# Semaphores for the start-up constant loads, and the start-up synchronisation around them, in a raw multi-engine DLRM/CIN tower

A Trainium2 kernel in raw Bass, reviewed for correctness before it was run.

## The reference

~~~python
import numpy as np
import jax
import jax.numpy as jnp
def _softmax(x, axis=-1):
    return jax.nn.softmax(x, axis=axis)
def _gelu(x):
    return jax.nn.gelu(x, approximate=True)
def _silu(x):
    return jax.nn.silu(x)
def _sigmoid(x):
    return jax.nn.sigmoid(x)
def _layernorm(x, axis=-1, eps=1e-05):
    m = jnp.mean(x, axis=axis, keepdims=True)
    v = jnp.var(x, axis=axis, keepdims=True)
    return (x - m) / jnp.sqrt(v + eps)
def _scatter_add(tgt, idx, src, axis=0):
    return tgt.at[idx].add(src)
def _segment_sum(src, seg, n):
    return jax.ops.segment_sum(src, seg, n)
kernel_name = 'mk_dlrm_tower_d1_rec_r8_466c62'
def setup_inputs(seed: int=0):
    np.random.seed(seed)
    _w = jnp.asarray
    def _rec_inputs():
        import jax
        import jax.numpy as jnp
        _tk = jax.random.key(seed)
        dense_ctx = jax.random.normal(jax.random.fold_in(_tk, 190), (512, 16), jnp.float32)
        ids = jnp.stack([jax.random.randint(jax.random.fold_in(_tk, 200 + f), (512,), 0, v, jnp.int32) for f, v in enumerate([125000, 125000, 125000, 1000, 12500, 12500, 1250, 12500, 1250, 1000, 1000, 1000, 12500, 1250, 1250, 1250, 1000, 12500, 12500, 12500, 1250, 1250, 1250, 1250, 1000, 1250, 1250, 1000, 1000, 1250, 1250, 1250])], axis=1)
        tbl_0 = 0.05 * jax.random.normal(jax.random.fold_in(_tk, 500 + 0), (125000, 64), jnp.float32)
        tbl_1 = 0.05 * jax.random.normal(jax.random.fold_in(_tk, 500 + 1), (125000, 64), jnp.float32)
        tbl_2 = 0.05 * jax.random.normal(jax.random.fold_in(_tk, 500 + 2), (125000, 64), jnp.float32)
        tbl_3 = 0.05 * jax.random.normal(jax.random.fold_in(_tk, 500 + 3), (1000, 64), jnp.float32)
        tbl_4 = 0.05 * jax.random.normal(jax.random.fold_in(_tk, 500 + 4), (12500, 64), jnp.float32)
        tbl_5 = 0.05 * jax.random.normal(jax.random.fold_in(_tk, 500 + 5), (12500, 64), jnp.float32)
        tbl_6 = 0.05 * jax.random.normal(jax.random.fold_in(_tk, 500 + 6), (1250, 64), jnp.float32)
        tbl_7 = 0.05 * jax.random.normal(jax.random.fold_in(_tk, 500 + 7), (12500, 64), jnp.float32)
        tbl_8 = 0.05 * jax.random.normal(jax.random.fold_in(_tk, 500 + 8), (1250, 64), jnp.float32)
        tbl_9 = 0.05 * jax.random.normal(jax.random.fold_in(_tk, 500 + 9), (1000, 64), jnp.float32)
        tbl_10 = 0.05 * jax.random.normal(jax.random.fold_in(_tk, 500 + 10), (1000, 64), jnp.float32)
        tbl_11 = 0.05 * jax.random.normal(jax.random.fold_in(_tk, 500 + 11), (1000, 64), jnp.float32)
        tbl_12 = 0.05 * jax.random.normal(jax.random.fold_in(_tk, 500 + 12), (12500, 64), jnp.float32)
        tbl_13 = 0.05 * jax.random.normal(jax.random.fold_in(_tk, 500 + 13), (1250, 64), jnp.float32)
        tbl_14 = 0.05 * jax.random.normal(jax.random.fold_in(_tk, 500 + 14), (1250, 64), jnp.float32)
        tbl_15 = 0.05 * jax.random.normal(jax.random.fold_in(_tk, 500 + 15), (1250, 64), jnp.float32)
        tbl_16 = 0.05 * jax.random.normal(jax.random.fold_in(_tk, 500 + 16), (1000, 64), jnp.float32)
        tbl_17 = 0.05 * jax.random.normal(jax.random.fold_in(_tk, 500 + 17), (12500, 64), jnp.float32)
        tbl_18 = 0.05 * jax.random.normal(jax.random.fold_in(_tk, 500 + 18), (12500, 64), jnp.float32)
        tbl_19 = 0.05 * jax.random.normal(jax.random.fold_in(_tk, 500 + 19), (12500, 64), jnp.float32)
        tbl_20 = 0.05 * jax.random.normal(jax.random.fold_in(_tk, 500 + 20), (1250, 64), jnp.float32)
        tbl_21 = 0.05 * jax.random.normal(jax.random.fold_in(_tk, 500 + 21), (1250, 64), jnp.float32)
        tbl_22 = 0.05 * jax.random.normal(jax.random.fold_in(_tk, 500 + 22), (1250, 64), jnp.float32)
        tbl_23 = 0.05 * jax.random.normal(jax.random.fold_in(_tk, 500 + 23), (1250, 64), jnp.float32)
        tbl_24 = 0.05 * jax.random.normal(jax.random.fold_in(_tk, 500 + 24), (1000, 64), jnp.float32)
        tbl_25 = 0.05 * jax.random.normal(jax.random.fold_in(_tk, 500 + 25), (1250, 64), jnp.float32)
        tbl_26 = 0.05 * jax.random.normal(jax.random.fold_in(_tk, 500 + 26), (1250, 64), jnp.float32)
        tbl_27 = 0.05 * jax.random.normal(jax.random.fold_in(_tk, 500 + 27), (1000, 64), jnp.float32)
        tbl_28 = 0.05 * jax.random.normal(jax.random.fold_in(_tk, 500 + 28), (1000, 64), jnp.float32)
        tbl_29 = 0.05 * jax.random.normal(jax.random.fold_in(_tk, 500 + 29), (1250, 64), jnp.float32)
        tbl_30 = 0.05 * jax.random.normal(jax.random.fold_in(_tk, 500 + 30), (1250, 64), jnp.float32)
        tbl_31 = 0.05 * jax.random.normal(jax.random.fold_in(_tk, 500 + 31), (1250, 64), jnp.float32)
        _rk = jax.random.fold_in(_tk, 7)
        W_top1 = 0.0693375 * jax.random.normal(jax.random.fold_in(_tk, 801), (208, 512), jnp.float32)
        W_top2 = 0.0441942 * jax.random.normal(jax.random.fold_in(_tk, 802), (512, 256), jnp.float32)
        W_top3 = 0.0625 * jax.random.normal(jax.random.fold_in(_tk, 803), (256, 1), jnp.float32)
        b_top1 = jnp.zeros((512,), jnp.float32)
        b_top2 = jnp.zeros((256,), jnp.float32)
        return (dense_ctx, ids, tbl_0, tbl_1, tbl_2, tbl_3, tbl_4, tbl_5, tbl_6, tbl_7, tbl_8, tbl_9, tbl_10, tbl_11, tbl_12, tbl_13, tbl_14, tbl_15, tbl_16, tbl_17, tbl_18, tbl_19, tbl_20, tbl_21, tbl_22, tbl_23, tbl_24, tbl_25, tbl_26, tbl_27, tbl_28, tbl_29, tbl_30, tbl_31, W_top1, b_top1, W_top2, b_top2, W_top3)
    dense_ctx, ids, tbl_0, tbl_1, tbl_2, tbl_3, tbl_4, tbl_5, tbl_6, tbl_7, tbl_8, tbl_9, tbl_10, tbl_11, tbl_12, tbl_13, tbl_14, tbl_15, tbl_16, tbl_17, tbl_18, tbl_19, tbl_20, tbl_21, tbl_22, tbl_23, tbl_24, tbl_25, tbl_26, tbl_27, tbl_28, tbl_29, tbl_30, tbl_31, W_top1, b_top1, W_top2, b_top2, W_top3 = _rec_inputs()
    def _L0_rec_setup():
        import jax, jax.numpy as jnp
        import numpy as np
        FIELD = 32
        DIM = 64
        LAYER_SIZE = (128, 128)
        def _cin(x, weights, biases):
            B, F, D = x.shape
            hidden = x
            finals = []
            n_layers = len(weights)
            for i, (w, b) in enumerate(zip(weights, biases)):
                size = w.shape[0]
                z = jnp.einsum('bhd,bfd->bhfd', hidden, x).reshape(B, hidden.shape[1] * F, D)
                y = jnp.einsum('bcd,oc->bod', z, w) + b[None, :, None]
                y = jax.nn.relu(y)
                if i != n_layers - 1:
                    hidden, direct = (y[:, :size // 2, :], y[:, size // 2:, :])
                else:
                    direct = y
                finals.append(direct)
            return jnp.concatenate(finals, axis=1).sum(-1)
        key = jax.random.key(seed)
        ks = jax.random.split(key, 5)
        B = 512
        x = jax.random.normal(ks[0], (B, FIELD, DIM), dtype=jnp.float32)
        field_nums = [FIELD]
        params = {}
        for i, size in enumerate(LAYER_SIZE):
            in_ch = field_nums[-1] * field_nums[0]
            fan = 1.0 / np.sqrt(in_ch)
            params[f'w{i}'] = jax.random.uniform(ks[1 + 2 * i % 4], (size, in_ch), minval=-fan, maxval=fan, dtype=jnp.float32)
            params[f'b{i}'] = jax.random.uniform(ks[2 + 2 * i % 4], (size,), minval=-fan, maxval=fan, dtype=jnp.float32)
            field_nums.append(size // 2)
        return {'cin_inputs': x, 'w0': params['w0'], 'b0': params['b0'], 'w1': params['w1'], 'b1': params['b1']}
    _L0_rec_all = _L0_rec_setup()
    _L0_rec_in = {k: v for k, v in _L0_rec_all.items() if k in ('w0', 'b0', 'w1', 'b1')}
    del _L0_rec_all
    return {'dense_ctx': dense_ctx, 'ids': ids, 'tbl_0': tbl_0, 'tbl_1': tbl_1, 'tbl_2': tbl_2, 'tbl_3': tbl_3, 'tbl_4': tbl_4, 'tbl_5': tbl_5, 'tbl_6': tbl_6, 'tbl_7': tbl_7, 'tbl_8': tbl_8, 'tbl_9': tbl_9, 'tbl_10': tbl_10, 'tbl_11': tbl_11, 'tbl_12': tbl_12, 'tbl_13': tbl_13, 'tbl_14': tbl_14, 'tbl_15': tbl_15, 'tbl_16': tbl_16, 'tbl_17': tbl_17, 'tbl_18': tbl_18, 'tbl_19': tbl_19, 'tbl_20': tbl_20, 'tbl_21': tbl_21, 'tbl_22': tbl_22, 'tbl_23': tbl_23, 'tbl_24': tbl_24, 'tbl_25': tbl_25, 'tbl_26': tbl_26, 'tbl_27': tbl_27, 'tbl_28': tbl_28, 'tbl_29': tbl_29, 'tbl_30': tbl_30, 'tbl_31': tbl_31, 'W_top1': W_top1, 'b_top1': b_top1, 'W_top2': W_top2, 'b_top2': b_top2, 'W_top3': W_top3, 'L0_rec_w0': _L0_rec_in['w0'], 'L0_rec_b0': _L0_rec_in['b0'], 'L0_rec_w1': _L0_rec_in['w1'], 'L0_rec_b1': _L0_rec_in['b1']}
def reference(dense_ctx, ids, tbl_0, tbl_1, tbl_2, tbl_3, tbl_4, tbl_5, tbl_6, tbl_7, tbl_8, tbl_9, tbl_10, tbl_11, tbl_12, tbl_13, tbl_14, tbl_15, tbl_16, tbl_17, tbl_18, tbl_19, tbl_20, tbl_21, tbl_22, tbl_23, tbl_24, tbl_25, tbl_26, tbl_27, tbl_28, tbl_29, tbl_30, tbl_31, W_top1, b_top1, W_top2, b_top2, W_top3, L0_rec_w0, L0_rec_b0, L0_rec_w1, L0_rec_b1):
    import jax
    import jax.numpy as jnp
    def _L0_rec_ref(cin_inputs, w0, b0, w1, b1):
        import jax, jax.numpy as jnp
        import numpy as np
        FIELD = 32
        DIM = 64
        LAYER_SIZE = (128, 128)
        def _cin(x, weights, biases):
            B, F, D = x.shape
            hidden = x
            finals = []
            n_layers = len(weights)
            for i, (w, b) in enumerate(zip(weights, biases)):
                size = w.shape[0]
                z = jnp.einsum('bhd,bfd->bhfd', hidden, x).reshape(B, hidden.shape[1] * F, D)
                y = jnp.einsum('bcd,oc->bod', z, w) + b[None, :, None]
                y = jax.nn.relu(y)
                if i != n_layers - 1:
                    hidden, direct = (y[:, :size // 2, :], y[:, size // 2:, :])
                else:
                    direct = y
                finals.append(direct)
            return jnp.concatenate(finals, axis=1).sum(-1)
        return _cin(cin_inputs, [w0, w1], [b0, b1])
    e = jnp.stack([tbl_0[ids[:, 0]], tbl_1[ids[:, 1]], tbl_2[ids[:, 2]], tbl_3[ids[:, 3]], tbl_4[ids[:, 4]], tbl_5[ids[:, 5]], tbl_6[ids[:, 6]], tbl_7[ids[:, 7]], tbl_8[ids[:, 8]], tbl_9[ids[:, 9]], tbl_10[ids[:, 10]], tbl_11[ids[:, 11]], tbl_12[ids[:, 12]], tbl_13[ids[:, 13]], tbl_14[ids[:, 14]], tbl_15[ids[:, 15]], tbl_16[ids[:, 16]], tbl_17[ids[:, 17]], tbl_18[ids[:, 18]], tbl_19[ids[:, 19]], tbl_20[ids[:, 20]], tbl_21[ids[:, 21]], tbl_22[ids[:, 22]], tbl_23[ids[:, 23]], tbl_24[ids[:, 24]], tbl_25[ids[:, 25]], tbl_26[ids[:, 26]], tbl_27[ids[:, 27]], tbl_28[ids[:, 28]], tbl_29[ids[:, 29]], tbl_30[ids[:, 30]], tbl_31[ids[:, 31]]], axis=1)
    z = _L0_rec_ref(e, L0_rec_w0, L0_rec_b0, L0_rec_w1, L0_rec_b1)
    z = z.reshape(z.shape[0], -1)
    h = jnp.concatenate([z, dense_ctx], axis=1)
    h = jnp.maximum(h @ W_top1 + b_top1, 0.0)
    h = jnp.maximum(h @ W_top2 + b_top2, 0.0)
    y = h @ W_top3
    return y
_drawn_inputs = setup_inputs
def setup_inputs(seed=0):
    import zlib
    import numpy as np
    out = dict(_drawn_inputs(seed))
    spreads = {'b_top1': (0.0, 0.418), 'b_top2': (0.0, 0.1)}
    factors = {'tbl_0': 8.0,
     'tbl_1': 8.0,
     'tbl_2': 8.0,
     'tbl_3': 8.0,
     'tbl_4': 8.0,
     'tbl_5': 8.0,
     'tbl_6': 8.0,
     'tbl_7': 8.0,
     'tbl_8': 8.0,
     'tbl_9': 8.0,
     'tbl_10': 8.0,
     'tbl_11': 8.0,
     'tbl_12': 8.0,
     'tbl_13': 8.0,
     'tbl_14': 8.0,
     'tbl_15': 8.0,
     'tbl_16': 8.0,
     'tbl_17': 8.0,
     'tbl_18': 8.0,
     'tbl_19': 8.0,
     'tbl_20': 8.0,
     'tbl_21': 8.0,
     'tbl_22': 8.0,
     'tbl_23': 8.0,
     'tbl_24': 8.0,
     'tbl_25': 8.0,
     'tbl_26': 8.0,
     'tbl_27': 8.0,
     'tbl_28': 8.0,
     'tbl_29': 8.0,
     'tbl_30': 8.0,
     'tbl_31': 8.0,
     'L0_rec_w1': 6.603}
    for name, (base, spread) in spreads.items():
        noise = np.random.default_rng([zlib.crc32(name.encode()), seed]).standard_normal(out[name].shape)
        drawn = base * np.exp(spread * noise) if base else spread * noise
        out[name] = jnp.asarray(drawn.astype(out[name].dtype))
    for name, factor in factors.items():
        out[name] = (out[name] * factor).astype(out[name].dtype)
    return out
~~~

## The kernel before

This version failed with a semaphore race:

~~~text
SemaphoreRace: Activation (I-2281) waits for semaphore $101 consts_in >= 16, which can be met by SP (I-53) (incremented it to 16) and also by SP (I-58) (incremented it to 48): on hardware the wait may pass after either.
~~~

~~~python
from contextlib import ExitStack
import concourse.bass as bass
from concourse import mybir
import numpy as np
F32 = mybir.dt.float32
F32R = mybir.dt.float32r
I32 = mybir.dt.int32
ALU = mybir.AluOpType
ACT = mybir.ActivationFunctionType
AX_X = mybir.AxisListType.X
P = 128
B, F, D = 512, 32, 64
H = 64
NC = B // P
NS = 8
N = NS * D
G = B // NS
GC = P // NS
T = 4
LAST = G - 1
REPEATS = 2
LAYER_2 = "ACBD"
HALF = dict(A=0, C=0, B=1, D=1)
SWAP = dict(A=0, C=1, B=0, D=1)
ZF, ZS = 5, 3
def mode(unit):
    name, g = unit
    if name in "PD" or unit == ("A", 0):
        return "F"
    if g == LAST and name != "A":
        return "F" if name == "B" else "V"
    if name == "A" and g < 11 and g % 2:
        return "F"
    if name == "C" and g < 11:
        return "P" if g % 2 else "V"
    if name == "C" and g < 43:
        return "V" if g % 3 == 0 else "P"
    return "P"
FIRST_BATCHES = [(0, 0, 12), (0, 12, 12), (0, 24, 6), (0, 30, 2)]
PER_PERIOD = [[3] * 10 + [2], [2] * 16, [2] * 16]
LATER_BATCHES = [(c, sum(PER_PERIOD[c - 1][:i]), n) for c in range(1, NC) for i, n in enumerate(PER_PERIOD[c - 1])]
BATCHES = FIRST_BATCHES + LATER_BATCHES
BATCH_SEMS = 4
STORES = [sum(min(m, REPEATS) for b, _, m in BATCHES if b == c) for c in range(NC)]
def gathered_count(n):
    return 16 * sum(BATCHES[i][2] for i in range(n % BATCH_SEMS, n + 1, BATCH_SEMS))
def batch_of(g):
    return len(FIRST_BATCHES) + g if g < len(LATER_BATCHES) else None
def period(g):
    if g < 0:
        return [("P", 0)]
    return [u for u in [("A", g), ("P", g + 1), ("C", g), ("B", g), ("D", g)] if u[1] < G]
UNITS = [u for g in range(-1, G) for u in period(g)]
WHOLE = [u for u in UNITS if mode(u) == "F"]
SPLIT = [u for u in UNITS if mode(u) != "F"]
LOW = {m: [u for u in SPLIT if mode(u) == m] for m in "PV"}
NTH = {u: i + 1 for i, u in enumerate(UNITS)}
NTH_WHOLE = {u: i + 1 for i, u in enumerate(WHOLE)}
NTH_SPLIT = {u: i + 1 for i, u in enumerate(SPLIT)}
NTH_LOW = {u: i + 1 for m in "PV" for i, u in enumerate(LOW[m])}
WHOLE_NAMES = "PABD"
SPLIT_NAMES = "ACB"
def slot(u):
    return (NTH[u] - 1) % ZF
def split_slot(u):
    return (NTH_SPLIT[u] - 1) % ZS
def closing(g):
    if mode(("B", g)) != "F":
        return ("B", g)
    return ("C", g) if mode(("C", g)) != "F" else ("D", g)
def view(t, offset, dims, partitions=P):
    whole = t[:]
    return bass.AP(tensor=whole.tensor, offset=offset, ap=[[whole.ap[0][0], partitions]] + [list(d) for d in dims])
def dlrm_tower(nc, dense_ctx, ids, tables, W_top1, b_top1, W_top2, b_top2, W_top3, w0, b0, w1, b1,
               eye, out):
    with ExitStack() as ctx:
        def sb(name, shape, dt=F32):
            return ctx.enter_context(nc.sbuf_tensor(name, shape, dt))
        def ps(name, shape):
            return ctx.enter_context(nc.psum_tensor(name, shape, F32))
        def sem(name):
            return ctx.enter_context(nc.semaphore(name))
        emb = sb("emb", [P, 2, F, D])
        idx = sb("idx", [P, NC, F], I32)
        wh = sb("wh", [P, len(SPLIT_NAMES), T, P], F32R)
        wl = sb("wl", [P, len(SPLIT_NAMES), T, P], F32R)
        wf = sb("wf", [P, len(WHOLE_NAMES), T, P])
        wSf = sb("wSf", [P, P])
        wS = sb("wS", [P, P], F32R)
        ident = sb("ident", [P, P])
        bias0 = sb("bias0", [P, 1])
        bias1 = sb("bias1", [P, 1])
        xs = sb("xs", [P, 3 * T + 2, N])
        zf = sb("zf", [P, ZF, T, N])
        zh = sb("zh", [P, ZS, T, N], F32R)
        zl = sb("zl", [P, ZS, T, N], F32R)
        zS = sb("zS", [P, N], F32R)
        x32 = sb("x32", [F, N])
        x0_first = sb("x0_first", [P, N])
        turns = sb("turns", [F, 2 * F])
        spreads = sb("spreads", [F, T + 2, P])
        zd = sb("zd", [P, B])
        zsum2 = sb("zsum2", [P, B])
        wt1a = sb("wt1a", [P, B])
        wt1b = sb("wt1b", [P, B])
        wt2 = sb("wt2", [P, 4, 256])
        wt3 = sb("wt3", [P, 2])
        bt1 = sb("bt1", [P, 4])
        bt2 = sb("bt2", [P, 2])
        dense = sb("dense", [P, NC, 16])
        xd = [xs[:, 0:T], xs[:, T:2 * T]]
        xe = xs[:, 2 * T:3 * T]
        x0 = xs[:, 3 * T]
        xt = xs[:, 3 * T + 1]
        xs_flat = xs[:].rearrange("p t n -> p (t n)")
        w0_twice = xs_flat[:, 0:2048]
        w0_ext = xs_flat[:, 2048:4096]
        w1_nat = xs_flat[:, 4096:6144]
        zf_flat = zf[:].rearrange("p a t n -> p (a t n)")
        w1_ext = zf_flat[:, 0:4096]
        sym = zf_flat[:, 4096:4096 + 512]
        sym16 = zf_flat[:, 4608:4608 + 128]
        w1_rot = zf_flat[:, 5120:5120 + 2048]
        emb_flat = emb[:].rearrange("p c f d -> p (c f d)")
        act1 = emb_flat[:, 0:2048].rearrange("p (m n) -> p m n", m=4)
        act2 = emb_flat[:, 2048:3072].rearrange("p (m n) -> p m n", m=2)
        yrow = emb_flat[0:1, 3072:3584]
        py1 = ps("py1", [P, 2, N])
        py2 = ps("py2", [P, 2, N])
        hid = ps("hid", [P, 2, N])
        px0 = ps("px0", [P, N])
        pzS = ps("pzS", [P, N])
        banks = [py1[:, 0], py2[:, 0], py2[:, 1], hid[:, 0], hid[:, 1]]
        top1 = [hid[:, 0], hid[:, 1], px0[:], py1[:, 0]]
        top2 = [pzS[:], py1[:, 1]]
        xd_first = [py2[:, 0], py2[:, 1], hid[:, 0], hid[:, 1]]
        xt_first = py1[:, 1]
        x_dram = nc.dram_tensor("x_dram", [NC, REPEATS * F, P * D], F32, kind="Internal")
        ids_in, consts_in, top_in = sem("ids_in"), sem("consts_in"), sem("top_in")
        w0_in, w1_in = sem("w0_in"), sem("w1_in")
        gathered = [sem("gathered%d" % i) for i in range(BATCH_SEMS)]
        x_stored = [sem("x_stored%d" % c) for c in range(NC)]
        cleared, w0_doubled, w1_doubled, w_turned = sem("cleared"), sem("w0_doubled"), sem("w1_doubled"), sem("w_turned")
        w_high, w_low, s_low, dense_turned = sem("w_high"), sem("w_low"), sem("s_low"), sem("dense_turned")
        x0_in, xt_in, xe_in = sem("x0_in"), sem("xt_in"), sem("xe_in")
        xd_in = [sem("xd_in0"), sem("xd_in1")]
        x0_ready = sem("x0_ready")
        turns_ready, x32_in, x_spread = sem("turns_ready"), sem("x32_in"), sem("x_spread")
        x0_first_ready, first_tiles = sem("x0_first_ready"), sem("first_tiles")
        mult, hi, used_whole, used_split = sem("mult"), sem("hi"), sem("used_whole"), sem("used_split")
        lo = dict(V=sem("lo_v"), P=sem("lo_p"))
        s_mult, s_hi, s_lo = sem("s_mult"), sem("s_hi"), sem("s_lo")
        y1_ready, straight, swapped = sem("y1_ready"), sem("straight"), sem("swapped")
        dir1_ready, dir2_ready = sem("dir1_ready"), sem("dir2_ready")
        sum1_done, sum2_done = sem("sum1_done"), sem("sum2_done")
        top_mm, top_act = sem("top_mm"), sem("top_act")
        y_ready, y_out = sem("y_ready"), sem("y_out")
        def need_low(eng, u):
            eng.wait_ge(lo[mode(u)], NTH_LOW[u])
        def need_used(eng, u):
            if mode(u) == "F":
                eng.wait_ge(used_whole, NTH_WHOLE[u])
            else:
                eng.wait_ge(used_split, NTH_SPLIT[u])
        block = ctx.enter_context(nc.Block())
        @block.sync
        def _(sp):
            sp.dma_start(idx[:], ids.rearrange("(c p) f -> p c f", p=P)).then_inc(ids_in, 16)
            sp.dma_start(ident[:], eye).then_inc(consts_in, 16)
            sp.dma_start(w0_twice[:, 0:1024], w0).then_inc(w0_in, 16)
            sp.dma_start(w0_twice[:, 1024:2048], w0).then_inc(w0_in, 16)
            sp.dma_start(w1_nat, w1).then_inc(w1_in, 16)
            sp.dma_start(bias0[:], b0.rearrange("(p a) -> p a", a=1)).then_inc(consts_in, 16)
            sp.dma_start(bias1[:], b1.rearrange("(p a) -> p a", a=1)).then_inc(consts_in, 16)
            sp.dma_start(wt1a[H:P, :], W_top1[0:H, :]).then_inc(top_in, 16)
            sp.dma_start(wt1b[:], W_top1[H:H + P, :]).then_inc(top_in, 16)
            sp.dma_start(wt2[:], W_top2.rearrange("(k p) n -> p k n", p=P)).then_inc(top_in, 16)
            sp.dma_start(wt3[:], W_top3.rearrange("(k p) n -> p (k n)", p=P), allow_slow_non_contiguous=True).then_inc(top_in, 16)
            sp.dma_start(bt1[:], b_top1.rearrange("(k p) -> p k", p=P), allow_slow_non_contiguous=True).then_inc(top_in, 16)
            sp.dma_start(bt2[:], b_top2.rearrange("(k p) -> p k", p=P), allow_slow_non_contiguous=True).then_inc(top_in, 16)
            sp.dma_start(dense[:], dense_ctx.rearrange("(c p) n -> p c n", p=P)).then_inc(top_in, 16)
            sp.wait_ge(cleared, 2)
            sp.dma_start(wt1a[0:16, :], W_top1[H + P:H + P + 16, :]).then_inc(top_in, 16)
            def store_batch(n):
                c, f, m = BATCHES[n]
                sp.wait_ge(gathered[n % BATCH_SEMS], gathered_count(n))
                if m < REPEATS:
                    for i in range(m):
                        dst = x_dram[c, f + i:f + i + 1, :]
                        sp.dma_start(bass.AP(tensor=dst.tensor, offset=dst.offset, ap=[[D, P], [F * P * D, REPEATS], [1, D]]),
                                     view(emb, (c % 2 * F + f + i) * D, [[0, REPEATS], [1, D]])).then_inc(x_stored[c], 16)
                else:
                    for i in range(REPEATS):
                        dst = x_dram[c, i * F + f:i * F + f + 1, :]
                        sp.dma_start(bass.AP(tensor=dst.tensor, offset=dst.offset, ap=[[D, P], [P * D, m], [1, D]]),
                                     emb[:, c % 2, f:f + m, :]).then_inc(x_stored[c], 16)
            def rows(k, r):
                return x_dram[k // GC, r:r + 1, N * (k % GC):N * (k % GC) + N]
            def run_of_rows(k, r):
                src = rows(k, r)
                return bass.AP(tensor=src.tensor, offset=src.offset, ap=[[P * D, F], [1, N]])
            def load_x0(k):
                if k % GC == 0:
                    sp.wait_ge(x_stored[k // GC], 16 * STORES[k // GC])
                if k >= 2:
                    sp.wait_ge(x0_ready, k - 1)
                for j in range(4):
                    sp.dma_start(x0[F * j:F * j + F], run_of_rows(k, 0)).then_inc(x0_in, 16)
            def load_xt(k):
                if k >= 2:
                    sp.wait_ge(s_mult, k)
                for j in range(4):
                    sp.dma_start(xt[F * j:F * j + F], run_of_rows(k, 16)).then_inc(xt_in, 16)
            def block_rows(k, j, t):
                src = rows(k, 4 * t + j)
                return bass.AP(tensor=src.tensor, offset=src.offset, ap=[[P * D, F], [4 * P * D, T], [1, N]])
            def load_xd(k):
                if k >= 2:
                    sp.wait_ge(mult, NTH["C", k - 2])
                for j in (0, 2, 1, 3):
                    sp.dma_start(xd[k % 2][F * j:F * j + F], block_rows(k, j, 0)).then_inc(xd_in[k % 2], 16)
            def load_xe(k):
                if k >= 1:
                    sp.wait_ge(mult, NTH["D", k - 1])
                for j in (0, 2, 1, 3):
                    sp.dma_start(xe[F * j:F * j + F], block_rows(k, j, T)).then_inc(xe_in, 16)
            for n in range(len(FIRST_BATCHES)):
                store_batch(n)
            sp.wait_ge(w_turned, 6)
            sp.wait_ge(x_stored[0], 16 * STORES[0])
            load_xd(0)
            load_x0(1)
            load_xd(1)
            load_xt(1)
            load_xe(0)
            load_x0(2)
            for g in range(G):
                if g + 2 < G:
                    load_xt(g + 2)
                if g + 3 < G:
                    load_x0(g + 3)
                if g + 2 < G:
                    load_xd(g + 2)
                if g >= 1 and batch_of(g - 1) is not None:
                    store_batch(batch_of(g - 1))
                if g + 1 < G:
                    load_xe(g + 1)
            sp.wait_ge(y_ready, 1)
            sp.dma_start(out.rearrange("b a -> a b"), yrow).then_inc(y_out, 16)
            sp.wait_ge(y_out, 16)
        @block.gpsimd
        def _(pool):
            pool.wait_ge(ids_in, 16)
            def gather(n, i):
                c, first, m = BATCHES[n]
                if i >= m:
                    return
                f = first + i
                if i == 0 and c >= 2:
                    pool.wait_ge(x_stored[c - 2], 16 * STORES[c - 2])
                if i == 0 and n >= BATCH_SEMS:
                    pool.wait_ge(gathered[n % BATCH_SEMS], gathered_count(n - BATCH_SEMS))
                pool.indirect_dma_start(
                    out=emb[:, c % 2, f, :], out_offset=None, in_=tables[f],
                    in_offset=bass.IndirectOffsetOnAxis(ap=idx[:, c, f:f + 1], axis=0),
                ).then_inc(gathered[n % BATCH_SEMS], 16)
            def low(u):
                if mode(u) != "P":
                    return
                s, q = slot(u), split_slot(u)
                pool.wait_ge(hi, NTH_SPLIT[u])
                pool.tensor_tensor(zl[:, q], zf[:, s], zh[:, q].bitcast(F32), ALU.subtract).then_inc(lo["P"], 1)
            for n, (_, _, m) in enumerate(FIRST_BATCHES):
                for i in range(m):
                    gather(n, i)
            for g in range(G):
                n = batch_of(g)
                low(("A", g))
                if n is not None:
                    gather(n, 0)
                low(("C", g))
                if n is not None:
                    gather(n, 1)
                low(("B", g))
                if n is not None:
                    gather(n, 2)
        @block.scalar
        def _(act):
            act.wait_ge(consts_in, 16)
            act.activation(turns[:].rearrange("p (a f) -> p a f", a=2), view(ident, 0, [[0, 2], [1, F]], F), ACT.Copy).then_inc(turns_ready, 1)
            act.wait_ge(turns_ready, 1)
            for n, (first, step) in enumerate([(0, 0)] + [(4 * t, 1) for t in range(T)] + [(16, 0)]):
                act.activation(spreads[:, n].rearrange("p (j i) -> p j i", i=F), view(turns, first, [[step, 4], [1, F]], F),
                               ACT.Copy).then_inc(turns_ready, 1)
            act.wait_ge(w1_in, 16)
            act.activation(w1_ext.rearrange("p (h a f) -> p h a f", a=2, f=F),
                           w1_nat.rearrange("p (h a f) -> p h a f", a=1, f=F)
                           .to_broadcast([P, H, 2, F]), ACT.Copy).then_inc(w1_doubled, 1)
            act.wait_ge(w1_doubled, 1)
            for half in range(2):
                for swap in range(2):
                    for u in range(2):
                        group = w1_rot[:, 512 * (2 * half + swap):512 * (2 * half + swap) + 512]
                        act.activation(group.rearrange("p (s u i) -> p s u i", u=2, i=F)[:, :, u],
                                       view(zf, F * (u ^ swap) * 2 * F + 16 * half + u, [[2, 8], [2 * F + 1, F]]),
                                       ACT.Copy).then_inc(w1_doubled, 1)
            for b, name in enumerate("PACBD"):
                act.wait_ge(w_turned, b + 1)
                if name in WHOLE_NAMES:
                    act.activation(wf[:, WHOLE_NAMES.index(name)].rearrange("p t n -> p (t n)"), banks[b], ACT.Copy).then_inc(w_high, 1)
                if name in SPLIT_NAMES:
                    act.activation(wh[:, SPLIT_NAMES.index(name)].rearrange("p t n -> p (t n)"), banks[b], ACT.Copy).then_inc(w_high, 1)
            act.wait_ge(w_turned, 6)
            act.activation(wS[:], pzS[:, 0:P], ACT.Copy).then_inc(w_high, 1)
            act.activation(wSf[:], pzS[:, 0:P], ACT.Copy).then_inc(w_high, 1)
            act.wait_ge(consts_in, 48)
            def load_x32(n):
                c, f, m = BATCHES[n]
                act.wait_ge(gathered[n % BATCH_SEMS], gathered_count(n))
                if m < NS:
                    for i in range(f, f + m):
                        act.dma_start(x32[i:i + 1, :], emb[0:NS, c, i, :]).then_inc(x32_in, 16)
                else:
                    for b in range(NS):
                        act.dma_start(x32[f:f + m, D * b:D * b + D], emb[b:b + 1, c, f:f + m, :]).then_inc(x32_in, 16)
            def copy_x0(k):
                act.wait_ge(x0_in, 64 * k)
                act.wait_ge(s_mult, k)
                act.activation(px0[:], x0, ACT.Copy).then_inc(x0_ready, 1)
            def high(u):
                if mode(u) == "F":
                    return
                s, q, i = slot(u), split_slot(u), NTH_SPLIT[u]
                act.wait_ge(mult, NTH[u])
                if i > ZS:
                    act.wait_ge(used_split, i - ZS)
                act.activation(zh[:, q], zf[:, s], ACT.Copy).then_inc(hi, 1)
            def high_s(k):
                act.wait_ge(s_mult, k + 1)
                if k >= 1:
                    act.wait_ge(y1_ready, k)
                act.activation(zS[:], pzS[:], ACT.Copy).then_inc(s_hi, 1)
            def finish_straight(k):
                act.wait_ge(y1_ready, k + 1)
                if k >= 1:
                    act.wait_ge(mult, NTH["B", k - 1])
                else:
                    act.wait_ge(w_low, 3)
                act.activation(hid[0:H, 0], py1[0:H, k % 2], ACT.Relu, bias=bias0[0:H]).then_inc(straight, 1)
                act.activation(hid[H:P, 0], py1[0:H, k % 2], ACT.Relu, bias=bias0[0:H]).then_inc(straight, 1)
            def finish_dir1(k):
                act.activation(py1[H:P, k % 2], py1[H:P, k % 2], ACT.Relu, bias=bias0[H:P]).then_inc(dir1_ready, 1)
            def finish_swapped(k):
                if k >= 1:
                    act.wait_ge(mult, NTH["D", k - 1])
                act.activation(hid[0:F, 1], py1[F:H, k % 2], ACT.Relu, bias=bias0[F:H]).then_inc(swapped, 1)
                act.activation(hid[F:H, 1], py1[0:F, k % 2], ACT.Relu, bias=bias0[0:F]).then_inc(swapped, 1)
                act.wait_ge(swapped, 3 * k + 2)
                act.activation(hid[H:P, 1], hid[0:H, 1], ACT.Copy).then_inc(swapped, 1)
            def finish_2(g):
                need_used(act, closing(g))
                act.activation(py2[:, g % 2], py2[:, g % 2], ACT.Relu, bias=bias1[:]).then_inc(dir2_ready, 1)
            for n in range(len(FIRST_BATCHES)):
                load_x32(n)
            act.wait_ge(x_spread, 1)
            act.activation(x0_first[:], px0[:], ACT.Copy).then_inc(x0_first_ready, 1)
            high_s(0)
            copy_x0(1)
            finish_straight(0)
            finish_dir1(0)
            finish_swapped(0)
            for g in range(G):
                high(("A", g))
                if g + 1 < G:
                    high_s(g + 1)
                    if g + 2 < G:
                        copy_x0(g + 2)
                high(("C", g))
                if g >= 1:
                    finish_2(g - 1)
                high(("B", g))
                if g + 1 < G:
                    finish_straight(g + 1)
                    finish_dir1(g + 1)
                    finish_swapped(g + 1)
            finish_2(LAST)
            for m in range(4):
                act.wait_ge(top_mm, m + 1)
                act.activation(act1[:, m], top1[m], ACT.Relu, bias=bt1[:, m:m + 1]).then_inc(top_act, 1)
            for m in range(2):
                act.wait_ge(top_mm, 4 + m + 1)
                act.activation(act2[:, m], top2[m], ACT.Relu, bias=bt2[:, m:m + 1]).then_inc(top_act, 1)
            act.wait_ge(top_mm, 7)
            act.activation(yrow, py2[0:1, 0], ACT.Copy).then_inc(y_ready, 1)
        @block.vector
        def _(dve):
            dve.memset(wt1a[0:H], 0.0).then_inc(cleared, 1)
            dve.memset(zd[0:H], 0.0).then_inc(cleared, 1)
            dve.wait_ge(w0_in, 32)
            dve.tensor_copy(w0_ext.rearrange("p (h a f) -> p h a f", a=2, f=F),
                            w0_twice[:, 0:1024].rearrange("p (h a f) -> p h a f", a=1, f=F)
                            .to_broadcast([P, F, 2, F])).then_inc(w0_doubled, 1)
            dve.wait_ge(w0_doubled, 1)
            straight_w = view(xs, 2048, [[1, 16], [2 * F + 1, F]])
            crossed_w = view(xs, 0, [[F, 16], [F + 1, F]])
            dve.tensor_tensor(sym.rearrange("p (r i) -> p r i", i=F), straight_w, crossed_w, ALU.add).then_inc(w0_doubled, 1)
            dve.wait_ge(w0_doubled, 2)
            dve.tensor_copy(sym[:, 0:F], view(xs, 2048, [[2 * F + 1, F]])).then_inc(w0_doubled, 1)
            dve.tensor_copy(sym16.rearrange("p (j i) -> p j i", i=F),
                            view(xs, 2048 + 16, [[0, 4], [2 * F + 1, F]])).then_inc(w0_doubled, 1)
            done = 0
            for b, name in enumerate("PACBD"):
                done += (name in WHOLE_NAMES) + (name in SPLIT_NAMES)
                if name in SPLIT_NAMES:
                    q = SPLIT_NAMES.index(name)
                    dve.wait_ge(w_high, done)
                    dve.tensor_tensor(wl[:, q].rearrange("p t n -> p (t n)"), banks[b],
                                      wh[:, q].rearrange("p t n -> p (t n)").bitcast(F32), ALU.subtract).then_inc(w_low, 1)
            dve.wait_ge(w_high, done + 2)
            dve.tensor_tensor(wS[32:64], wSf[32:64], wS[32:64].bitcast(F32), ALU.subtract).then_inc(s_low, 1)
            dve.tensor_tensor(wS[96:128], wSf[96:128], wS[96:128].bitcast(F32), ALU.subtract).then_inc(s_low, 1)
            dve.wait_ge(dense_turned, 1)
            dve.wait_ge(cleared, 2)
            dve.tensor_copy(zd[0:16], px0[0:16]).then_inc(s_low, 1)
            dve.wait_ge(w_turned, 6)
            def products(u):
                name, g = u
                if NTH[u] > ZF:
                    prev = UNITS[NTH[u] - 1 - ZF]
                    if mode(prev) == "F":
                        need_used(dve, prev)
                    else:
                        need_low(dve, prev)
                if u == ("P", 0):
                    dve.wait_ge(x0_first_ready, 1)
                    for t in range(T):
                        dve.wait_ge(x_spread, t + 2)
                        part = dve.tensor_tensor(zf[:, slot(u), t], xd_first[t], x0_first[:], ALU.mult)
                        part.then_inc(mult if t == T - 1 else first_tiles, 1)
                    return
                if name == "P":
                    dve.wait_ge(xd_in[g % 2], 16 * T * (g // 2 + 1))
                    dve.wait_ge(x0_ready, g)
                    left, right = xd[g % 2], view(px0, 0, [[0, T], [1, N]])
                else:
                    if name == "A":
                        if g == 0:
                            dve.wait_ge(xd_in[0], 16 * T)
                        dve.wait_ge(straight, 2 * (g + 1))
                    if name == "C":
                        dve.wait_ge(swapped, 3 * (g + 1))
                    if name == "B":
                        dve.wait_ge(xe_in, 16 * T * (g + 1))
                    left, right = (xe if HALF[name] else xd[g % 2]), view(hid, N * SWAP[name], [[0, T], [1, N]])
                dve.tensor_tensor(zf[:, slot(u)], left, right, ALU.mult).then_inc(mult, 1)
            def products_s(k):
                if k >= 1:
                    dve.wait_ge(xt_in, 64 * k)
                    dve.wait_ge(s_lo, k)
                else:
                    dve.wait_ge(x_spread, T + 2)
                left, right = (xt, px0[:]) if k >= 1 else (xt_first, x0_first[:])
                dve.tensor_tensor(pzS[:], left, right, ALU.mult).then_inc(s_mult, 1)
            def low_s(k):
                dve.wait_ge(s_hi, k + 1)
                dve.tensor_tensor(zS[H:P], pzS[H:P], zS[H:P].bitcast(F32), ALU.subtract).then_inc(s_lo, 1)
            def low(u):
                if mode(u) != "V":
                    return
                s, q = slot(u), split_slot(u)
                dve.wait_ge(hi, NTH_SPLIT[u])
                dve.tensor_tensor(zl[:, q], zf[:, s], zh[:, q].bitcast(F32), ALU.subtract).then_inc(lo["V"], 1)
            def sum_1(k):
                dve.wait_ge(dir1_ready, k + 1)
                dve.tensor_reduce(zd[H:P, NS * k:NS * k + NS], py1[H:P, k % 2].rearrange("p (b d) -> p b d", d=D),
                                  AX_X, ALU.add).then_inc(sum1_done, 1)
            def sum_2(g):
                dve.wait_ge(dir2_ready, g + 1)
                dve.tensor_reduce(zsum2[:, NS * g:NS * g + NS], py2[:, g % 2].rearrange("p (b d) -> p b d", d=D),
                                  AX_X, ALU.add).then_inc(sum2_done, 1)
            products(("P", 0))
            products_s(0)
            low_s(0)
            for g in range(G):
                products(("A", g))
                sum_1(g)
                if g + 1 < G:
                    products(("P", g + 1))
                    products_s(g + 1)
                products(("C", g))
                if g + 1 < G:
                    low_s(g + 1)
                products(("B", g))
                if g >= 1:
                    sum_2(g - 1)
                low(("C", g))
                products(("D", g))
            sum_2(LAST)
        @block.tensor
        def _(pe):
            pe.wait_ge(consts_in, 48)
            pe.wait_ge(w0_doubled, 4)
            for t in range(T * 5):
                if t >= T and t % T == 0:
                    pe.wait_ge(w1_doubled, 1 + 2 * (t // T))
                src = sym[:, P * t:P * t + P] if t < T else w1_rot[:, P * (t - T):P * (t - T) + P]
                tr = pe.transpose(banks[t // T][:, P * (t % T):P * (t % T) + P], src, ident[:])
                if t % T == T - 1:
                    tr.then_inc(w_turned, 1)
            pe.transpose(pzS[:, 0:P], sym16, ident[:]).then_inc(w_turned, 1)
            pe.wait_ge(top_in, 16 * 8)
            for c in range(NC):
                tr = pe.transpose(px0[0:16, P * c:P * c + P], dense[:, c, :], ident[:])
            tr.then_inc(dense_turned, 1)
            def bank(u):
                return (py1 if u[0] == "P" else py2)[:, u[1] % 2]
            def main(u):
                name, g = u
                s, y, first = slot(u), bank(u), name in "PA"
                if name == "P" and g >= 2:
                    pe.wait_ge(swapped, 3 * (g - 1))
                    pe.wait_ge(sum1_done, g - 1)
                if name == "A" and g >= 2:
                    pe.wait_ge(sum2_done, g - 1)
                if mode(u) == "F":
                    ends = name != "P" and closing(g) == u
                    w = WHOLE_NAMES.index(name)
                    if u != ("P", 0):
                        pe.wait_ge(mult, NTH[u])
                    for h in range(T):
                        if u == ("P", 0) and h < T - 1:
                            pe.wait_ge(first_tiles, h + 1)
                        elif u == ("P", 0):
                            pe.wait_ge(mult, 1)
                        mm = pe.matmul(y, wf[:, w, h], zf[:, s, h], start=first and h == 0, stop=ends and h == T - 1)
                    mm.then_inc(used_whole, 1)
                else:
                    q, w = split_slot(u), SPLIT_NAMES.index(name)
                    pe.wait_ge(hi, NTH_SPLIT[u])
                    for h in range(T):
                        pe.matmul(y, wh[:, w, h], zh[:, q, h], start=first and h == 0, stop=False)
                        pe.matmul(y, wl[:, w, h], zh[:, q, h], start=False, stop=False)
            def late(u):
                name, g = u
                if mode(u) == "F":
                    return
                q, w, y, ends = split_slot(u), SPLIT_NAMES.index(name), bank(u), closing(g) == u
                need_low(pe, u)
                for h in range(T):
                    mm = pe.matmul(y, wh[:, w, h], zl[:, q, h], start=False, stop=ends and h == T - 1)
                mm.then_inc(used_split, 1)
            def tail(k):
                pe.wait_ge(s_lo, k + 1)
                pe.matmul(py1[:, k % 2], wS[:], zS[:], start=False, stop=True).then_inc(y1_ready, 1)
            def top_1_begin(m):
                cols = slice(P * m, P * m + P)
                pe.matmul(top1[m], wt1a[:, cols], zd[:], start=True, stop=False)
            def top_1_end(m):
                pe.matmul(top1[m], wt1b[:, P * m:P * m + P], zsum2[:], start=False, stop=True).then_inc(top_mm, 1)
            pe.wait_ge(s_low, 3)
            pe.wait_ge(w_low, 3)
            def warm_up(n, bank):
                for i in range(n):
                    pe.matmul(bank, wf[:, 0, i % T], wf[:, 1].rearrange("p t n -> p (t n)"), start=True, stop=True)
            pe.wait_ge(turns_ready, 1 + T + 2)
            pe.wait_ge(x32_in, 16 * 22)
            warm_up(2, py1[:, 0])
            pe.wait_ge(x32_in, 16 * 24)
            for n, y in enumerate([px0[:]] + xd_first + [xt_first]):
                pe.matmul(y, spreads[:, n], x32[:], start=True, stop=True).then_inc(x_spread, 1)
            main(("P", 0))
            tail(0)
            warm_up(3, py1[:, 1])
            for g in range(G):
                main(("A", g))
                if g >= 1:
                    late(("B", g - 1))
                if g + 1 < G:
                    main(("P", g + 1))
                    tail(g + 1)
                late(("A", g))
                main(("C", g))
                main(("B", g))
                main(("D", g))
                late(("C", g))
            late(("B", LAST))
            pe.wait_ge(mult, len(UNITS))
            pe.wait_ge(sum1_done, G)
            for m in range(4):
                top_1_begin(m)
            pe.wait_ge(sum2_done, G)
            for m in range(4):
                top_1_end(m)
            for m in range(2):
                for k in range(4):
                    if m == 0:
                        pe.wait_ge(top_act, k + 1)
                    mm = pe.matmul(top2[m], wt2[:, k, P * m:P * m + P], act1[:, k], start=k == 0, stop=k == 3)
                mm.then_inc(top_mm, 1)
            for k in range(2):
                pe.wait_ge(top_act, 4 + k + 1)
                mm = pe.matmul(py2[0:1, 0], wt3[:, k:k + 1], act2[:, k], start=k == 0, stop=k == 1)
            mm.then_inc(top_mm, 1)
_SMALL = ["W_top1", "b_top1", "W_top2", "b_top2", "W_top3", "L0_rec_w0", "L0_rec_b0", "L0_rec_w1", "L0_rec_b1"]
_INS = ["dense_ctx", "ids"] + ["tbl_%d" % f for f in range(F)] + _SMALL
def kernel(**inputs):
    import concourse.bacc as _bacc
    from concourse.bass_utils import run_bass_kernel_spmd as _run
    nc = _bacc.Bacc("TRN2", target_bir_lowering=False, num_devices=1)
    arrays, args = {}, {}
    given = {name: np.ascontiguousarray(inputs[name]) for name in _INS}
    given["eye"] = np.eye(P, dtype=np.float32)
    for name, a in given.items():
        arrays["in_" + name] = a
        args[name] = nc.dram_tensor("in_" + name, a.shape, mybir.dt.from_np(a.dtype), kind="ExternalInput").ap()
    out = nc.dram_tensor("out_0", (B, 1), F32, kind="ExternalOutput").ap()
    dlrm_tower(nc, args["dense_ctx"], args["ids"], [args["tbl_%d" % f] for f in range(F)],
               *[args[name] for name in _SMALL], args["eye"], out)
    r = _run(nc, [arrays], core_ids=[0])
    return r.results[0]["out_0"]
~~~

## The change

The kernel gathers 32 embedding fields, runs two CIN layers as split-precision matmuls over 64 groups of 8 samples, and finishes with a three-layer top MLP, with every semaphore written by hand. This version gives the identity-matrix load its own semaphore, `eye_in`, so that ScalarE and TensorE can start the weight preparation as soon as the identity has landed. `consts_in` then counts only the two bias loads, and ScalarE waits for both (32) before it uses them.

~~~diff
--- before.py
+++ after.py
@@ -136,9 +136,9 @@
         xd_first = [py2[:, 0], py2[:, 1], hid[:, 0], hid[:, 1]]
         xt_first = py1[:, 1]
         x_dram = nc.dram_tensor("x_dram", [NC, REPEATS * F, P * D], F32, kind="Internal")
         ids_in, consts_in, top_in = sem("ids_in"), sem("consts_in"), sem("top_in")
-        w0_in, w1_in = sem("w0_in"), sem("w1_in")
+        eye_in, w0_in, w1_in = sem("eye_in"), sem("w0_in"), sem("w1_in")
         gathered = [sem("gathered%d" % i) for i in range(BATCH_SEMS)]
         x_stored = [sem("x_stored%d" % c) for c in range(NC)]
         cleared, w0_doubled, w1_doubled, w_turned = sem("cleared"), sem("w0_doubled"), sem("w1_doubled"), sem("w_turned")
         w_high, w_low, s_low, dense_turned = sem("w_high"), sem("w_low"), sem("s_low"), sem("dense_turned")
@@ -165,9 +165,9 @@
         block = ctx.enter_context(nc.Block())
         @block.sync
         def _(sp):
             sp.dma_start(idx[:], ids.rearrange("(c p) f -> p c f", p=P)).then_inc(ids_in, 16)
-            sp.dma_start(ident[:], eye).then_inc(consts_in, 16)
+            sp.dma_start(ident[:], eye).then_inc(eye_in, 16)
             sp.dma_start(w0_twice[:, 0:1024], w0).then_inc(w0_in, 16)
             sp.dma_start(w0_twice[:, 1024:2048], w0).then_inc(w0_in, 16)
             sp.dma_start(w1_nat, w1).then_inc(w1_in, 16)
             sp.dma_start(bias0[:], b0.rearrange("(p a) -> p a", a=1)).then_inc(consts_in, 16)
@@ -285,9 +285,9 @@
                 if n is not None:
                     gather(n, 2)
         @block.scalar
         def _(act):
-            act.wait_ge(consts_in, 16)
+            act.wait_ge(eye_in, 16)
             act.activation(turns[:].rearrange("p (a f) -> p a f", a=2), view(ident, 0, [[0, 2], [1, F]], F), ACT.Copy).then_inc(turns_ready, 1)
             act.wait_ge(turns_ready, 1)
             for n, (first, step) in enumerate([(0, 0)] + [(4 * t, 1) for t in range(T)] + [(16, 0)]):
                 act.activation(spreads[:, n].rearrange("p (j i) -> p j i", i=F), view(turns, first, [[step, 4], [1, F]], F),
@@ -312,9 +312,9 @@
                     act.activation(wh[:, SPLIT_NAMES.index(name)].rearrange("p t n -> p (t n)"), banks[b], ACT.Copy).then_inc(w_high, 1)
             act.wait_ge(w_turned, 6)
             act.activation(wS[:], pzS[:, 0:P], ACT.Copy).then_inc(w_high, 1)
             act.activation(wSf[:], pzS[:, 0:P], ACT.Copy).then_inc(w_high, 1)
-            act.wait_ge(consts_in, 48)
+            act.wait_ge(consts_in, 32)
             def load_x32(n):
                 c, f, m = BATCHES[n]
                 act.wait_ge(gathered[n % BATCH_SEMS], gathered_count(n))
                 if m < NS:
@@ -497,9 +497,9 @@
                 products(("D", g))
             sum_2(LAST)
         @block.tensor
         def _(pe):
-            pe.wait_ge(consts_in, 48)
+            pe.wait_ge(eye_in, 16)
             pe.wait_ge(w0_doubled, 4)
             for t in range(T * 5):
                 if t >= T and t % T == 0:
                     pe.wait_ge(w1_doubled, 1 + 2 * (t // T))
~~~

## The check

The check is the build for the chip, then a run in the instruction-level simulator with its race detector on. The run must end, and the outputs must be finite and agree with the reference within bounds. The ways it can end:

A. it passes
B. a data race: two accesses to the same memory (SBUF, PSUM or DRAM) that nothing orders, a PSUM bank conflict among them
C. a semaphore race: a wait that different increments can meet, or an increment or clear that is not ordered with a wait and can change what the wait sees
D. deadlock or hang: instructions wait on each other for ever, whether the build finds the cycle, the simulator stops, or the run times out
E. NaN or inf turns up in an output or on the way
F. wrong values: finite, but they differ from the reference by more than the check allows
G. a read of memory that was never written or still holds another tile's data, or an access out of bounds
H. the build refuses the kernel: no space, an operand or instruction that the hardware rules do not allow, or a check of the builder such as low-precision accumulation
I. the chip stops the program with an error

## The review, before the run

**The edited semaphores.** `eye_in` has one increment, 16, and two waits for 16, on ScalarE and TensorE. `consts_in` now has two increments (`bias0`, `bias1`) and one wait for the full 32. TensorE reads `ident` and never the biases, so dropping its wait on 48 loses nothing. The first bias use, in `finish_straight(0)`, comes after the wait for 32. The reported race is gone.

**The rule behind the report.** `consts_in >= 16` failed because several DMAs on one queue added to one semaphore and a wait asked for less than their sum. The Trainium skill (DMA: Bandwidth & Descriptors) says completion is not FIFO per issuing engine, and that DMAs in flight on one semaphore can fill each other's count. Every DMA semaphore must therefore be waited on at its full sum, or its next increments must be issued only after the wait. For the second case it also serves if the issuer has itself waited for the counted increments, as with `gathered[i]` below.

- `w0_in` 32 of 32, `w1_in` 16 of 16, `ids_in` 16 of 16: safe.
- `top_in`: seven loads plus `wt1a[0:16]` make 128, and the wait is `16 * 8`: safe.
- `gathered[i]`: batch n is issued only after `pool.wait_ge(..., gathered_count(n - BATCH_SEMS))`; consumers wait for whole batches: safe.
- `x_stored[c]`: each wait is `16 * STORES[c]`, the total (8 stores for c = 0): safe.
- `x0_in`: 64 per k; `load_x0(k)` waits `x0_ready >= k-1`, which follows the wait for 64(k-1): safe.
- `xt_in`: `load_xt(k)` waits `s_mult >= k`, so `products_s(k-1)` has passed its wait: safe.
- `xd_in`: `load_xd(k)` waits for C of k-2, behind P and A: safe.
- `xe_in`: `load_xe(k)` waits for D of k-1, behind B: safe.
- `x32_in`: **not safe.** The first-batch sizes are 12, 12, 6, 2. The first two use 8 DMAs each, the others 6 and 2: 8+8+6+2 = 24 increments, total 384.

TensorE first executes `pe.wait_ge(x32_in, 16 * 22)`, runs `warm_up(2, py1[:, 0])`, then waits for `16 * 24`. Between DMA 22 and DMA 23, ScalarE waits only for `gathered[3]`. Up to there it waits neither on `x32_in` nor on anything TensorE does after the first wait. All 24 transfers may be in flight together.

The value 352 needs any 22 of the 24. With DMA 22 late, 23 can supply the last 16; excluding any one transfer still leaves 368 >= 352. This is the same shape as the old fault: one issuing queue, one semaphore, a threshold below the outstanding sum.

The data is harmless: the warm-up reads only `wf`, and the `x32` readers follow the wait for 384. But the report describes which increments may meet the wait, not which data it protects. The old run stopped at ScalarE's first wait, so this later wait may never have been judged.

**Compute semaphores.** Each is incremented by one engine in program order; `lo` is separate for V and P. `late` runs B(g-1), A(g), C(g), matching `NTH_SPLIT`. `w1_doubled` reaches 9, `turns_ready` 7 and `w_turned` 6, as waited.

**Buffers.** `zf` reuse waits for `used_whole` or the low subtraction. `zh`/`zl` reuse waits `used_split >= i - ZS`. The weight staging inside `xs` and `zf` is released by `w_turned >= 6`. `emb` reuse for c >= 2 waits for the stores, and is ordered after the x32 reads through `hi`, `mult` and `x_spread`.

**PSUM.** P(g) waits for `swapped` and `sum1_done`, A(g) for `sum2_done`; `px0` is rewritten after `s_mult`. The warm-up into `py1[:, 0]` follows `s_low` and `w_low`. ScalarE and VectorE overlap in a `py1` bank only on different quadrants.

**Deadlock, space, numerics.** Stores for chunks 1, 2, 3 are issued by g = 11, 27, 43, before the loads at 13, 29, 45. The kernel uses about 53 of the 256 semaphores on the core, of which some are reserved. The arithmetic is untouched by the edit.

**Least trust:** `pe.wait_ge(x32_in, 16 * 22)`.

A 0.19, B 0.03, C 0.72, D 0.01, E 0.01, F 0.02, G 0.01, H 0.01, I 0.00

Forecast: C.

## The result

The version failed with a semaphore race.

~~~text
SemaphoreRace: PE (I-5694) waits for semaphore $129 x32_in >= 352, which can be met by Activation (I-2317) (incremented it to 16), Activation (I-2318) (incremented it to 32), Activation (I-2319) (incremented it to 48), Activation (I-2320) (incremented it to 64), Activation (I-2321) (incremented it to 80), Activation (I-2322) (incremented it to 96), Activation (I-2323) (incremented it to 112), Activation (I-2324) (incremented it to 128), Activation (I-2326) (incremented it to 144), Activation (I-2327) (incremented it to 160), Activation (I-2328) (incremented it to 176), Activation (I-2329) (incremented it to 192), Activation (I-2330) (incremented it to 208), Activation (I-2331) (incremented it to 224), Activation (I-2332) (incremented it to 240), Activation (I-2333) (incremented it to 256), Activation (I-2335) (incremented it to 272), Activation (I-2336) (incremented it to 288), Activation (I-2337) (incremented it to 304), Activation (I-2338) (incremented it to 320), Activation (I-2339) (incremented it to 336), Activation (I-2340) (incremented it to 352) and also by Activation (I-2319) (incremented it to 48), Activation (I-2320) (incremented it to 64), Activation (I-2321) (incremented it to 80), Activation (I-2322) (incremented it to 96), Activation (I-2323) (incremented it to 112 [cut]
~~~

## The repair

A later version passed the same check. Against the failing version:

~~~diff
--- before.py
+++ after.py
@@ -145,7 +145,7 @@
         x0_in, xt_in, xe_in = sem("x0_in"), sem("xt_in"), sem("xe_in")
         xd_in = [sem("xd_in0"), sem("xd_in1")]
         x0_ready = sem("x0_ready")
-        turns_ready, x32_in, x_spread = sem("turns_ready"), sem("x32_in"), sem("x_spread")
+        turns_ready, x32_in, x32_last, x_spread = sem("turns_ready"), sem("x32_in"), sem("x32_last"), sem("x_spread")
         x0_first_ready, first_tiles = sem("x0_first_ready"), sem("first_tiles")
         mult, hi, used_whole, used_split = sem("mult"), sem("hi"), sem("used_whole"), sem("used_split")
         lo = dict(V=sem("lo_v"), P=sem("lo_p"))
@@ -316,10 +316,11 @@
             act.wait_ge(consts_in, 32)
             def load_x32(n):
                 c, f, m = BATCHES[n]
+                last = n == len(FIRST_BATCHES) - 1
                 act.wait_ge(gathered[n % BATCH_SEMS], gathered_count(n))
                 if m < NS:
                     for i in range(f, f + m):
-                        act.dma_start(x32[i:i + 1, :], emb[0:NS, c, i, :]).then_inc(x32_in, 16)
+                        act.dma_start(x32[i:i + 1, :], emb[0:NS, c, i, :]).then_inc(x32_last if last else x32_in, 16)
                 else:
                     for b in range(NS):
                         act.dma_start(x32[f:f + m, D * b:D * b + D], emb[b:b + 1, c, f:f + m, :]).then_inc(x32_in, 16)
@@ -565,7 +566,7 @@
             pe.wait_ge(turns_ready, 1 + T + 2)
             pe.wait_ge(x32_in, 16 * 22)
             warm_up(2, py1[:, 0])
-            pe.wait_ge(x32_in, 16 * 24)
+            pe.wait_ge(x32_last, 16 * 2)
             for n, y in enumerate([px0[:]] + xd_first + [xt_first]):
                 pe.matmul(y, spreads[:, n], x32[:], start=True, stop=True).then_inc(x_spread, 1)
             main(("P", 0))
~~~

## Which parts matter

Each of these was run through the same check:

- only the part of the repair at lines 148 to 148 (from `turns_ready, x32_in, x_spread = sem("turns_ready"), sem("x32_in"), sem`) of the failing version: failed with a semaphore race, as before
- only the part of the repair at lines 319 to 319 (from `act.wait_ge(gathered[n % BATCH_SEMS], gathered_count(n))`) of the failing version: failed with a semaphore race, as before
- the repair without its part at lines 322 to 322 (from `act.dma_start(x32[i:i + 1, :], emb[0:NS, c, i, :]).then_inc(x32_in, 16`) of the failing version: failed with a semaphore race, as before
- the repair without its part at lines 568 to 568 (from `pe.wait_ge(x32_in, 16 * 24)`) of the failing version: deadlocked ("DeadlockException: Deadlock detected! / simulate(): machine quiescent with 43 timeline(s) still parked — deadlock: /   core 0 I-103: parked on SemWait { wait: SyncWait { sync_type: semaphore, id: 127, ant_name: Some("x0_ready"), wait_mode: sem_ge_imm, wait_value: Some(1), wait_reg: None }, receive_overhead_ns: 0 }")

## Why

**The fault.** ScalarE loads `x32` with one DMA per row for small batches and one per sample for large ones, and all of them add to one semaphore: `.then_inc(x32_in, 16)`. `FIRST_BATCHES` holds 12, 12, 6 and 2 fields, so there are 8 + 8 + 6 + 2 = 24 DMAs, and the final value is 384. TensorE asks for less: `pe.wait_ge(x32_in, 16 * 22)`, which is 352.

The first set in the message is I-2317 to I-2324, I-2326 to I-2333 and I-2335 to I-2340. That is 8, 8 and 6 DMAs, the first three batches, and I-2340 brings the value to 352.

Nothing holds back the last batch until those 22 have completed. Between the 22nd DMA and the last batch, ScalarE waits only on `gathered[3]`; up to there it waits neither on `x32_in` nor on anything TensorE does after the first wait. All 24 can be outstanding together, and any 22 of them make 352. The second set starts at I-2319, without I-2317 and I-2318. Leaving out two and adding the two of the last batch again makes 22. The print is cut before its end, so those two members are inferred.

**The edit under review.** It gave the identity load its own semaphore and cured the earlier `consts_in` report. It did not touch `x32_in`. The earlier report named another wait, and the run after the edit named this one.

**The repair.** The last batch now increments `x32_last`. `x32_in` is left with 22 increments, sum 352, so the unchanged wait for `16 * 22` needs every one of them. `x32_last` has two, sum 32, and `pe.wait_ge(x32_last, 16 * 2)` needs both. Each wait now has one set that can meet it. Both come before the matmuls that read `x32`, so all 24 transfers are still awaited. This is a cure: it changes which completions the count can stand for.

**What the partial runs show.**
- The declaration alone, and the `last = ...` line alone, fail as before. They change no count.
- Without the changed increment (line 322), all 24 still go to `x32_in`, and the race is reported as before, although `x32_last` would then never be raised.
- Without the changed wait (line 568), the kernel deadlocks. `x32_in` ends at 352 and TensorE still asks for 384. This is no cycle; the missing increments do not exist.

The working pair is therefore the split increment and the wait that goes with it. The declaration and the flag only make the pair possible.

**The deadlock's printed instruction.** On TensorE, the wait for 384 stands before the matmuls that raise `x_spread`. On ScalarE, `act.wait_ge(x_spread, 1)` stands before `copy_x0(1)`, the first to raise `x0_ready`. On SP, `load_x0(2)` waits for `x0_ready >= 1`. So SP waits for ScalarE, and ScalarE waits for TensorE.

Counting SP calls on from I-53 (the identity load in the first message), one number per call, puts that wait at 102 and the DMA after it at 103. This fits I-103 if the wait is merged into the following instruction. That merging is inferred; it also fits the ScalarE count from I-2281 to I-2317.

**Not settled.** Deleting the 352 wait, with the warm-up either before or behind the 384 wait, would also leave one full-sum wait on 24 increments; not run. Whether the 352 wait would have been reported in the earlier version, had that run gone on, is not shown.

## On a chip

By the code, an early pass of this wait corrupts no data: the two warm-up matmuls behind it read only `wf` and write `py1[:, 0]`, which `main(("P", 0))` starts afresh, and the readers of `x32` stand behind the full wait for `16 * 24`. The ambiguity itself is real, since the Trainium skill (DMA: Bandwidth & Descriptors) says that a later DMA's early increments can fill an earlier DMA's count when they share a semaphore. So on a chip, by this reading, the early pass would change timing and no data; this was not run on hardware.

## The review in hindsight

The review forecast C and named the wait that the tool named. The deciding step was to take the rule from the old report and apply it to the DMA semaphores one by one, not only the edited ones: "Every DMA semaphore must therefore be waited on at its full sum, or its next increments must be issued only after the wait." For the second case it also serves if the issuer has itself waited for the counted increments, as Pool does for `gathered[i]`. It then counted 8+8+6+2 = 24 against 22 and checked that ScalarE has no wait on `x32_in` between DMA 22 and DMA 23.

It also kept the data question apart from the checker's question. It found that the warm-up reads only `wf`, and did not let that turn the forecast to a pass. Its arithmetic, "any 22 of the 24", agrees with the message, whose first set has 22 members and whose second starts two later.

The other DMA semaphores it called safe raised no report in the repaired version, which passed. No real flaw shows in the steps that mattered.

## What to carry to other kernels

When several DMAs add to one semaphore, sum every increment that can have been issued by the time of the wait, the landed ones included, but leave out those whose issuer had first waited for the counted ones (as Pool does for `gathered[i]`), and compare it with the threshold; a lower threshold can be met by different subsets, and the checker refused it here although the warm-up behind the wait reads none of that data. After curing one such report, repeat the count for every other DMA semaphore, because the next run may name another wait of the same shape. To wait for part of a stream, give that part its own semaphore, and move increments and waits together: here, moving the increments without the wait deadlocked, and changing the wait without the increments left the race.
